# A change to a kernel

A Trainium2 kernel in Tile for eight cores. Each change is traced through the code before it is run; then its result is given, and at the end why.

## The inputs

From the reference program:

~~~python
kernel_name = 'mk_sandwich_d1_jaxref_r4_b7be8c'
~~~

The reference program's inputs, by name, type and shape, before any split over the cores:

~~~text
L0_attn_x: bfloat16 [2, 4096, 256]
L0_attn_W_in: bfloat16 [1024, 256]
L0_attn_W_x: bfloat16 [34, 512]
L0_attn_W_dt: bfloat16 [512, 1]
L0_attn_b_dt: bfloat16 [512]
L0_attn_A_log: bfloat16 [512, 16]
L0_attn_B_bias: bfloat16 [16]
L0_attn_C_bias: bfloat16 [16]
L0_attn_B_norm_w: bfloat16 [16]
L0_attn_C_norm_w: bfloat16 [16]
L0_attn_rope_freqs: bfloat16 [8]
L0_attn_D: bfloat16 [512]
L0_attn_W_out: bfloat16 [256, 512]
L0_ffn_ln1_g: bfloat16 [256]
L0_ffn_ln1_b: bfloat16 [256]
L0_ffn_w1: bfloat16 [1024, 256]
L0_ffn_b1: bfloat16 [1024]
L0_ffn_ln2_g: bfloat16 [1024]
L0_ffn_ln2_b: bfloat16 [1024]
L0_ffn_w2: bfloat16 [256, 1024]
L0_ffn_b2: bfloat16 [256]
~~~

## The kernel

This version passes the check below. Parts that the changes do not touch are left out, as marked.

~~~python
import contextlib
import numpy as np
import concourse.bass as bass
from concourse import mybir
A = mybir.AluOpType
F = mybir.ActivationFunctionType
bf = mybir.dt.bfloat16
f32 = mybir.dt.float32
i32 = mybir.dt.int32
X = mybir.AxisListType.X
ENG = mybir.EngineType
NT = 9
NC = 1088
NP = 1090
SBS = [(0, 6), (6, 9)]
E1B = 7
HEAT = (3, 5)
HALO = [48, 24, 24, 24] + [12] * 12
DECAY = 16.7
PIECES = [(64, 576), (576, 1088), (0, 64)]
def col(t):
    return 0 if t == 0 else 64 + 128 * (t - 1)
def input_shard_spec():
    return {}
def kernel(tc, ins, outs):
    nc = tc.nc
    V, S, G, T = nc.vector, nc.scalar, nc.gpsimd, nc.tensor
# ... lines 28 to 38 left out
    P = es.enter_context(tc.sbuf_pool(name="P", bufs=1))
    DR = es.enter_context(tc.tile_pool(name="DR", bufs=1, space=bass.MemoryType.DRAM))
    QF = es.enter_context(tc.sbuf_pool(name="QF", bufs=1))
    fs = contextlib.ExitStack()
    FP = fs.enter_context(tc.sbuf_pool(name="FP", bufs=1))
    F2 = fs.enter_context(tc.sbuf_pool(name="F2", bufs=3))
    PF = fs.enter_context(tc.psum_pool(name="PF", bufs=7))
    PW = fs.enter_context(tc.psum_pool(name="PW", bufs=1))
    def mm():
        return PF.tile([128, 512], f32, name="mm", tag="mm")
    def mmb():
        return PF.tile([128, 1024], bf, name="mmb", tag="mm")
    xt = P.tile([128, NT, 256], bf, name="xt")
# ... lines 52 to 56 left out
    fl = P.tile([128, 10], f32, name="fl")
    nc.sync.dma_start(out=fl[:], in_=ftab[bass.ds(pid, 1), :, :].rearrange("o p f -> (o p) f"))
    def vec(name, n, pool=P, eng=nc.sync):
        t = pool.tile([128, n], bf, name="v_" + name)
        eng.dma_start(out=t[:], in_=ins[name][:].rearrange("(c p) -> p c", p=128))
        return t
    def bc(name, o, eng=nc.sync):
        a = ins[name][:]
        eng.dma_start(out=o, in_=a.unsqueeze(0).to_broadcast([128, a.shape[0]]))
    Alog = FP.tile([128, 4, 16], bf, name="Alog")
    nc.scalar.dma_start(out=Alog[:], in_=ins["L0_attn_A_log"][:, :].rearrange("(c p) s -> p c s", p=128))
    WinT = FP.tile([128, 2, 1024], bf, name="WinT")
    nc.scalar.dma_start_transpose(WinT[:], ins["L0_attn_W_in"][:, :])
    w1T = FP.tile([128, 2, 1024], bf, name="w1T")
    w2T = FP.tile([128, 8, 256], bf, name="w2T")
    WoT = P.tile([128, 4, 256], bf, name="WoT")
# ... lines 73 to 75 left out
    wxn = FP.tile([34, 512], bf, name="wxn")
    nc.gpsimd.dma_start(out=wxn[:], in_=ins["L0_attn_W_x"][:, :])
    wdt = FP.tile([128, 4], bf, name="wdt")
    nc.gpsimd.dma_start(out=wdt[:], in_=ins["L0_attn_W_dt"][:, :].rearrange("(c p) o -> p (c o)", p=128))
    bdt = vec("L0_attn_b_dt", 4, FP, nc.gpsimd)
    g2 = vec("L0_ffn_ln2_g", 8, FP)
    g1 = vec("L0_ffn_ln1_g", 2, FP)
    be1 = vec("L0_ffn_ln1_b", 2, FP)
    be2 = vec("L0_ffn_ln2_b", 8, FP)
    b1 = vec("L0_ffn_b1", 8, FP)
    bias32 = FP.tile([128, 32], bf, name="bias32")
    nw32 = FP.tile([128, 32], bf, name="nw32")
# ... lines 88 to 91 left out
    frq = FP.tile([128, 8], bf, name="frq")
    bc("L0_attn_rope_freqs", frq[:])
    Dd = vec("L0_attn_D", 4, FP)
    b2b = FP.tile([128, 256], bf, name="b2b")
    bc("L0_ffn_b2", b2b[:])
    ident = P.tile([128, 128], bf, name="ident")
    onesb = P.tile([128, 128], bf, name="onesb")
    V.memset(onesb[:], 1.0)
    G.affine_select(out=ident[:], in_=onesb[:], pattern=[[1, 128]], compare_op=A.is_equal, fill=0.0, base=0, channel_multiplier=-1)
    mhalf = P.tile([128, 32], f32, name="mhalf")
    V.memset(mhalf[:], -0.5)
    phalf = P.tile([128, 32], f32, name="phalf")
    V.memset(phalf[:], 0.5)
    eps5 = P.tile([128, 1], f32, name="eps5")
    V.memset(eps5[:], 1e-5)
    eps10 = P.tile([128, 1], f32, name="eps10")
    V.memset(eps10[:], 1e-10)
    onesf = P.tile([128, 128], f32, name="onesf")
    V.memset(onesf[:], 1.0)
    o512f = FP.tile([128, 128], f32, name="o512f")
    V.memset(o512f[:], 1.0 / 512)
    tri = FP.tile([128, 128], f32, name="tri")
    G.affine_select(out=tri[:], in_=onesf[:], pattern=[[1, 128]], compare_op=A.is_ge, fill=0.0, base=0, channel_multiplier=-1)
    ntop = FP.tile([128, 128], f32, name="ntop")
    V.memset(ntop[:], 0.0)
    V.memset(ntop[0:64, :], -1.0)
    o512 = FP.tile([128, 1], bf, name="o512")
    V.memset(o512[:], 1.0 / 512)
    xz = FP.tile([128, 256], bf, name="xz")
    V.memset(xz[:], 0.0)
    o1024 = P.tile([128, 128], bf, name="o1024")
    V.memset(o1024[:], 1.0 / 1024)
    xp = P.tile([128, 4, NP], bf, name="xp")
    sz = P.tile([128, 4, NP], bf, name="sz")
    dt16 = P.tile([128, 4, NP], bf, name="dt16")
    at = ax = QF.tile([128, 4, NP], bf, name="at", tag="qa")
    rr = QF.tile([128, 4, NP], bf, name="rr", tag="qb")
    rx = QF.tile([128, 4, NP], bf, name="rx", tag="qc")
    G.memset(dt16[:, :, NC:NP], 0.0)
    G.memset(rr[:, :, NC:NP], 0.0)
    mx = FP.tile([128, NT + 1], f32, name="mx")
    V.memset(mx[:, 0:1], 0.0)
    hl = P.tile([128, 64], f32, name="hl")
    V.memset(hl[:], 0.0)
    WxT = FP.tile([128, 4, 34], bf, name="WxT")
    WxB = FP.tile([128, 4, 2, 128], bf, name="WxB")
    wdtf = FP.tile([128, 4], f32, name="wdtf")
    bdtf = FP.tile([128, 4], f32, name="bdtf")
    def rpow(o, i, n, scale, eps, half, pool):
        t = pool.tile([128, 32], f32, name="rpt")
        V.tensor_scalar(t[:, 0:n], i, scale, eps, A.mult, A.add)
        G.tensor_tensor(o, t[:, 0:n], half[:, 0:n], A.pow)
    ms_ = tc.manual_schedule(engines={ENG.Activation, ENG.PE, ENG.Pool})
    ms_.__enter__()
    md_ = tc.manual_schedule(engines={ENG.DVE})
    md_.__enter__()
    warm = PW.tile([128, 512], f32, name="warm", tag="mw")
    for _ in range(22):
        T.matmul(warm[:, 0:256], o1024[:], xz[:], start=True, stop=True)
    Ac = P.tile([128, 64], f32, name="Ac")
    S.activation(Ac[:], Alog[:].rearrange("p c s -> p (c s)"), F.Exp)
    epst = FP.tile([128, 1], f32, name="epst")
    V.memset(epst[:], 1e-5)
    S.preload_act_table(F.Sqrt)
    st = FP.tile([128, NT, 6], f32, name="st")
    mv = FP.tile([128, NT, 2], f32, name="mv")
    sd = FP.tile([128, NT], f32, name="sd")
    rs = FP.tile([128, NT], f32, name="rs")
    xnT = FP.tile([128, 2, NP], bf, name="xnT")
    V.memset(mv[:, 0, :], 1.0)
    def ln_stats(g_):
        for j in g_:
            q = 64 if j == 0 else 128
            V.bn_stats(st[0:q, j, :], xt[0:q, j, :])
            if j != g_[0]:
                i = g_[g_.index(j) - 1]
                q = 64 if i == 0 else 128
                V.bn_aggr(mv[0:q, i, :], st[0:q, i, :])
        q = 64 if g_[-1] == 0 else 128
        V.bn_aggr(mv[0:q, g_[-1], :], st[0:q, g_[-1], :])
    def ln_apply(js):
        p = mmb()
        o = 0
        for j in js:
            q = 64 if j == 0 else 128
            xn = F2.tile([128, 256], bf, name="xn")
            V.tensor_scalar(xn[0:q, :], xt[0:q, j, :], mv[0:q, j, 0:1], rs[0:q, j:j + 1], A.subtract, A.mult)
            for k in range(2):
                T.transpose(p[:, k * 512 + o:k * 512 + o + q], xn[0:q, k * 128:(k + 1) * 128], ident[0:q, 0:q])
            o += q
        pv = p[:].rearrange("p (k c) -> p k c", k=2)[:, :, 0:o]
        S.activation(xnT[:, :, col(js[0]):col(js[0]) + o], pv, F.Identity)
    def proj(e0, a, b):
        n = b - a
        r = []
        if n == 64:
            p = mm()
            for e in range(4):
                for k in range(2):
                    T.matmul(p[:, e * 64:(e + 1) * 64], WinT[:, k, (e0 + e) * 128:(e0 + e + 1) * 128], xnT[:, k, a:b], start=k == 0, stop=k == 1)
            return [p]
        for e in range(4):
            p = mm()
            for k in range(2):
                T.matmul(p[:, 0:n], WinT[:, k, (e0 + e) * 128:(e0 + e + 1) * 128], xnT[:, k, a:b], start=k == 0, stop=k == 1)
            r.append(p)
        return r
    def proj1(e, a, b):
        p = mm()
        for k in range(2):
            T.matmul(p[:, 0:b - a], WinT[:, k, e * 128:(e + 1) * 128], xnT[:, k, a:b], start=k == 0, stop=k == 1)
        return p
    def psilu(ps_, dst, a, b, es_=range(4)):
        if b - a == 64:
            S.activation(dst[:, :, a:b], ps_[0][:, 0:256].rearrange("p (e n) -> p e n", e=4), F.Silu)
            return
        for e in es_:
            S.activation(dst[:, e, a:b], ps_[e][:, 0:b - a], F.Silu)
    def heat(n):
        w = mm()
        for _ in range(n):
            T.matmul(w[:, 0:256], o1024[:], xz[:], start=True, stop=True)
    absw = FP.tile([128, 4], f32, name="absw")
    def abs_sum(w, o):
        for i in range(2):
            V.tensor_reduce(absw[:, o + i:o + i + 1], w[:, i * 1024:(i + 1) * 1024], axis=X, op=A.add, apply_absolute_value=True)
    ln_stats((1, 2, 3, 4))
    S.activation(sd[:, 1:5], mv[:, 1:5, 1], F.Sqrt, bias=epst[:])
    V.bn_stats(st[:, 5, :], xt[:, 5, :])
    V.reciprocal(rs[:, 1:5], sd[:, 1:5])
    ln_apply((1, 2, 3, 4))
    pt = mmb()
# ... lines 224 to 232 left out
    V.tensor_copy(bdtf[:], bdt[:])
    V.reciprocal(rs[:, 5:9], sd[:, 5:9])
    V.reciprocal(rs[:, 0:1], sd[:, 0:1])
    V.tensor_scalar(rs[0:64, 0:1], rs[0:64, 0:1], fl[0:64, 1:2], None, A.mult)
    psilu(px0, xp, *PIECES[0], es_=(0, 1))
# ... lines 238 to 247 left out
    W1g = P.tile([128, 2, 1024], bf, name="W1g")
    W2c = P.tile([128, 8, 257], bf, name="W2c")
    b1p = P.tile([128, 8], f32, name="b1p")
    cbc = P.tile([128, 256], f32, name="cbc")
    m1s = P.tile([128, 2], f32, name="m1s")
    t1 = FP.tile([128, 2, 1024], bf, name="t1")
    t2 = P.tile([128, 8, 256], bf, name="t2")
    w2x = FP.tile([128, 8, 256], bf, name="w2x")
    thr = FP.tile([128, 4], f32, name="thr")
    diagD = P.tile([128, 4, 128], bf, name="diagD")
    def pw():
        return PW.tile([128, 512], f32, name="mw", tag="mw")
    def flat(t):
        return t[:].rearrange("p a b -> p (a b)")
    def tern(src, tmp, tn, idx, eng=V):
        eng.tensor_scalar(tmp, src, thr[:, 2 + idx:3 + idx], None, A.is_lt)
        eng.tensor_scalar(tn, src, thr[:, idx:idx + 1], None, A.is_gt)
        eng.tensor_tensor(tn, tn, tmp, A.subtract)
    be2b = FP.tile([128, 8, 128], bf, name="be2b")
    g2f = P.tile([128, 8], f32, name="g2f")
    Ddf = P.tile([128, 4], f32, name="Ddf")
    g1f = FP.tile([128, 2], f32, name="g1f")
    G.tensor_copy(be2b[:], be2[:].unsqueeze(2).to_broadcast([128, 8, 128]))
    psilu(proj(0, *PIECES[2]), xp, *PIECES[2])
    th = FP.tile([128, NC], f32, name="th")
    lam = P.tile([128, NC], bf, name="lam")
    acc = FP.tile([128, 8], f32, name="acc")
    frqf = FP.tile([128, 8], f32, name="frqf")
    RT = P.tile([128, NT, 34], bf, name="RT")
    bn = FP.tile([128, NT, 32], f32, name="bn")
    sq = FP.tile([128, NT, 32], f32, name="sq")
    ms = FP.tile([128, 2 * NT], f32, name="ms")
    r2 = FP.tile([128, 2 * NT], f32, name="r2")
    lb = lam[:].unsqueeze(1)
    def products(a, b, la, lz, eng):
        eng.tensor_tensor(at[:, :, a:b], dt16[:, :, a:b], lb[:, :, a:b].to_broadcast([128, 4, b - a]), A.mult)
        eng.tensor_tensor(rr[:, :, a:b], dt16[:, :, a:b], at[:, :, a:b], A.subtract)
    def products2(a, b, la, lz, eng):
        eng.tensor_tensor(rx[:, :, la:lz], rr[:, :, la + 1:lz + 1], xp[:, :, la:lz], A.mult)
        eng.tensor_tensor(ax[:, :, a:b], at[:, :, a:b], xp[:, :, a:b], A.mult)
    def gates(k, a, b):
        pl = mm()
        for c in range(4):
            T.matmul(pl[:, 0:b - a], WxB[:, c, 1, :], xp[:, c, a:b], start=c == 0, stop=c == 3)
        S.activation(th[:, a:b], pl[:, 0:b - a], F.Tanh, scale=0.5)
        pd = mm()
        for c in range(4):
            T.matmul(pd[:, 0:b - a], WxB[:, c, 0, :], xp[:, c, a:b], start=c == 0, stop=c == 3)
        return pd
    pds = [gates(0, *PIECES[0])]
    V.tensor_copy(Ddf[:], Dd[:])
    V.tensor_copy(g1f[:], g1[:])
    p = pw()
    T.matmul(p[:, 0:4], onesf[:], absw[:], start=True, stop=True)
    V.tensor_reduce(m1s[:], p[:, 0:4].rearrange("p (a b) -> p a b", b=2), axis=X, op=A.add)
    V.tensor_scalar(m1s[:], m1s[:], 1.0 / 262144, 1e-5, A.mult, A.max)
    V.tensor_scalar(thr[:, 0:2], m1s[:], 0.5, None, A.mult)
    V.tensor_scalar(thr[:, 2:4], m1s[:], -0.5, None, A.mult)
    V.tensor_scalar(g2f[:], g2[:], m1s[:, 1:2], None, A.mult)
    V.memset(W2c[:, :, 256:257], 1.0)
    rm1 = FP.tile([128, 1], f32, name="rm1")
    V.reciprocal(rm1[:], m1s[:, 0:1])
    tern(flat(w2T)[:, 0:1024], flat(w2x)[:, 0:1024], flat(t2)[:, 0:1024], 1, G)
    V.tensor_scalar(lam[:, 64:576], th[:, 64:576], 0.5, 0.5, A.mult, A.add)
# ... lines 312 to 314 left out
    for i, (a, b) in enumerate(PIECES):
        for c in range(4):
            S.activation(dt16[:, c, a:b], pds[i][:, 0:b - a], F.Softplus, scale=wdtf[:, c:c + 1], bias=bdtf[:, c:c + 1], **({"accum_out": acc[:, i * 4 + c:i * 4 + c + 1]} if i < 2 else {}))
    S.activation(frqf[:], frq[:], F.Softplus)
    ps = mm()
# ... lines 320 to 327 left out
    V.tensor_reduce(ms[:], sq[:].rearrange("p j (b s) -> p (j b) s", b=2), axis=X, op=A.add)
    rpow(r2[:], ms[:], 2 * NT, 1.0 / 16, float(np.finfo(np.float32).eps), mhalf, F2)
    V.tensor_tensor(bn[:], bn[:], nw32[:].unsqueeze(1).to_broadcast([128, NT, 32]), A.mult)
    pz = proj(4, *PIECES[0])
# ... lines 332 to 335 left out
    accr = FP.tile([128, 1], f32, name="accr")
    V.tensor_reduce(accr[:], acc[:], axis=X, op=A.add)
    ptot = PW.tile([128, 512], f32, name="mw", tag="mw")
# ... lines 339 to 343 left out
    win = FP.tile([128, 3, 4], f32, name="win")
    wa = FP.tile([128, 4, 16], f32, name="wa")
    worst = FP.tile([128, 1], f32, name="worst")
    isbad = FP.tile([128, 1], f32, name="isbad")
    badi = P.tile([1, 1], i32, name="badi")
# ... lines 349 to 354 left out
    tot = P.tile([128, 1], f32, name="tot")
    V.tensor_copy(tot[:], ptot[:, 0:1])
    tots = P.tile([128, 8, 1], f32, name="tots")
# ... lines 358 to 365 left out
    md = FP.tile([128, NT], f32, name="md")
# ... lines 367 to 370 left out
    pc = PW.tile([128, 512], f32, name="mw", tag="mw")
# ... lines 372 to 381 left out
    MG = float(1.5 * 2 ** 23)
    dg = P.tile([128, NT, 17, 128], bf, name="dg")
    def exact_state():
        FB = ff.enter_context(tc.sbuf_pool(name="FB", bufs=1))
        G_ = FB.tile([128, 64], f32, name="fG")
        cum0 = FB.tile([128, 1], f32, name="fcum")
        first = FB.tile([128, 1], f32, name="ffirst")
# ... lines 389 to 392 left out
        with tc.For_i(0, (me % 4) * 16, 1) as i:
            B1 = 65
            xb = FB.tile([128, 256], bf, name="fx")
            nc.sync.dma_start(out=xb[0:B1, :], in_=x[bass.ds(nc.s_assert_within((me - me % 4) * 1024 + i * 64, 0, 7104), B1), :])
            fst = FB.tile([128, 6], f32, name="fst")
            fmv = FB.tile([128, 2], f32, name="fmv")
            fr = FB.tile([128, 1], f32, name="fr")
            V.bn_stats(fst[0:B1, :], xb[0:B1, :])
            V.bn_aggr(fmv[0:B1, :], fst[0:B1, :])
            S.activation(fr[0:B1, :], fmv[0:B1, 1:2], F.Sqrt, bias=epst[0:B1, :])
            V.reciprocal(fr[0:B1, :], fr[0:B1, :])
            fxn = FB.tile([128, 256], bf, name="fxn")
            V.tensor_scalar(fxn[0:B1, :], xb[0:B1, :], fmv[0:B1, 0:1], fr[0:B1, :], A.subtract, A.mult)
# ... lines 406 to 408 left out
            fxT = FB.tile([128, 2, 128], bf, name="fxT")
# ... lines 410 to 414 left out
            fxp = FB.tile([128, 4, 128], bf, name="fxp")
# ... lines 416 to 420 left out
            fla = FB.tile([128, 128], f32, name="fla")
            S.activation(fla[:, 0:B1], p[:, 128:128 + B1], F.Tanh, scale=0.5)
            V.tensor_scalar(fla[:, 0:B1], fla[:, 0:B1], 0.5, 0.5, A.mult, A.add)
            V.tensor_tensor(fla[:, 0:1], fla[:, 0:1], first[:], A.max)
            V.memset(first[:], 0.0)
            fdt = FB.tile([128, 4, 128], bf, name="fdt")
            for c in range(4):
                S.activation(fdt[:, c, 0:B1], p[:, 0:B1], F.Softplus, scale=wdtf[:, c:c + 1], bias=bdtf[:, c:c + 1])
            fat = FB.tile([128, 4, 128], bf, name="fat")
            frr = FB.tile([128, 4, 128], bf, name="frr")
# ... lines 431 to 433 left out
            frx = FB.tile([128, 4, 64], bf, name="frx")
# ... lines 435 to 439 left out
            fwT = FB.tile([64, 512], bf, name="fwT")
# ... lines 441 to 446 left out
            fmd = FB.tile([64, 1], f32, name="fmd")
            V.tensor_copy(fmd[:], p[0:64, 16:17])
            fb = FB.tile([64, 16], f32, name="fb")
# ... lines 450 to 453 left out
            fcu = FB.tile([64, 1], f32, name="fcu")
            V.tensor_tensor(fcu[:], p[0:64, 0:1], cum0[0:64, :], A.add)
            V.tensor_tensor(cum0[:], cum0[:], p[:, 1:2], A.add)
            fsq = FB.tile([64, 16], f32, name="fsq")
            fms = FB.tile([64, 1], f32, name="fms")
            V.tensor_tensor(fsq[:], fb[:], fb[:], A.mult)
            V.tensor_reduce(fms[:], fsq[:], axis=X, op=A.add)
            V.tensor_scalar(fms[:], fms[:], 1.0 / 16, float(np.finfo(np.float32).eps), A.mult, A.add)
            G.tensor_tensor(fms[:], fms[:], mhalf[0:64, 0:1], A.pow)
            V.scalar_tensor_tensor(fb[:], fb[:], fms[:], nw32[0:64, 0:16], A.mult, A.mult)
            fan = FB.tile([64, 2, 8], f32, name="fan")
            fkk = FB.tile([64, 2, 8], f32, name="fkk")
            fsc = FB.tile([64, 2, 8], f32, name="fsc")
# ... lines 467 to 469 left out
            V.tensor_tensor(fan[:], fan[:], fkk[:], A.subtract)
            S.activation(fsc[:], fan[:], F.Sin, scale=float(2 * np.pi * (1 - 2e-7)))
            fq = [FB.tile([64, 8], f32, name=f"fq{t}") for t in range(4)]
            f2 = fb[:].rearrange("p (s t) -> p s t", t=2)
# ... lines 474 to 477 left out
            fR = FB.tile([64, 16], bf, name="fR")
# ... lines 479 to 481 left out
            fdg = FB.tile([64, 16, 64], bf, name="fdg")
            G.affine_select(out=fdg[:], in_=fR[:].unsqueeze(2).to_broadcast([64, 16, 64]), pattern=[[0, 16], [1, 64]], compare_op=A.is_equal, fill=0.0, base=0, channel_multiplier=-1)
            for c in range(4):
                fg = FB.tile([128, 16, 64], bf, name="fg")
                for h in range(2):
                    p = mm()
                    for s in range(8):
                        k = c * 16 + h * 8 + s
                        T.matmul(p[:, s * 64:(s + 1) * 64], fwT[:, c * 128:(c + 1) * 128], fdg[:, h * 8 + s, :], start=True, stop=True)
                        fE = FB.tile([128, 64], f32, name="fE")
                        S.activation(fE[:], fdt[:, c, 0:64], F.Exp, scale=Ac[:, k:k + 1])
                        V.tensor_tensor_scan(fg[:, h * 8 + s, :], fE[:], p[:, s * 64:(s + 1) * 64], G_[:, k:k + 1], A.mult, A.add)
                V.tensor_copy(G_[:, c * 16:(c + 1) * 16], fg[:, :, 63])
# ... lines 495 to 502 left out
    pmk = FP.tile([128, 8], f32, name="pmk")
    V.tensor_tensor(pmk[:], fl[:, 2:10], tots[:].rearrange("p r o -> p (r o)"), A.mult)
    off = FP.tile([128, 1], f32, name="off")
    V.tensor_reduce(off[:], pmk[:], axis=X, op=A.add)
    ang = FP.tile([128, 2, NT, 8], f32, name="ang")
    kk = FP.tile([128, 2, NT, 8], f32, name="kk")
# ... lines 509 to 512 left out
    wT = P.tile([128, NT, 512], bf, name="wT")
    rT = P.tile([128, NT, 512], bf, name="rT")
    def wt(j, p):
        q = 64 if j == 0 else 128
        js = slice(col(j), col(j) + q)
        for c in range(4):
            T.matmul(p[0:q, c * 128:(c + 1) * 128], ax[:, c, js], ident[:], start=True, stop=False)
            T.matmul(p[0:q, c * 128:(c + 1) * 128], rx[:, c, js], ident[:], start=False, stop=True)
        S.activation(wT[0:q, j, :], p[0:q, :], F.Identity)
    def rt(js, p):
        for i, j in enumerate(js):
            for c in range(4):
                T.transpose(p[:, i * 512 + c * 128:i * 512 + (c + 1) * 128], rx[:, c, col(j):col(j) + 128], ident[:])
        S.activation(rT[:, js[0]:js[0] + len(js), :].rearrange("p j d -> p (j d)"), p[:, 0:len(js) * 512], F.Identity)
    sc = FP.tile([128, 2, NT, 8], f32, name="sc")
    S.preload_act_table(F.Sin)
    S.activation(sc[:], ang[:], F.Sin, scale=float(2 * np.pi * (1 - 2e-7)))
    S.preload_act_table(F.Exp)
    for j in (1, 2, 3, 4, 5, 0):
# ... lines 532 to 534 left out
    cb = FP.tile([128, NT, 16], f32, name="cb")
# ... lines 536 to 538 left out
    m1 = FP.tile([128, NT, 2, 8], f32, name="m1")
    m2 = FP.tile([128, NT, 2, 8], f32, name="m2")
    m3 = FP.tile([128, NT, 2, 8], f32, name="m3")
    m4 = FP.tile([128, NT, 2, 8], f32, name="m4")
# ... lines 543 to 556 left out
    def diag(j, s0, s1):
        G.affine_select(out=dg[:, j, s0:s1, :], in_=RT[:, j, s0:s1].unsqueeze(2).to_broadcast([128, s1 - s0, 128]), pattern=[[0, s1 - s0], [1, 128]], compare_op=A.is_equal, fill=0.0, base=0, channel_multiplier=-1)
# ... lines 559 to 563 left out
    cbr = FP.tile([128, NT], f32, name="cbr")
# ... lines 565 to 572 left out
    cdr = DR.tile([16, 1024], bf, name="cdr")
    ct = FP.tile([16, 1024], bf, name="ct")
# ... lines 575 to 579 left out
    V.scalar_tensor_tensor(b1p[:], b1[:], rm1[:], cb1[:, 0:8], A.mult, A.add)
    V.scalar_tensor_tensor(cbc[:], cb1[:, 256:512], m1s[:, 1:2], b2b[:], A.mult, A.add)
    for s0, s1 in ((4, 8), (8, 12), (12, 17)):
        for j in range(SBS[0][1]):
# ... lines 584 to 586 left out
    Q = es.enter_context(tc.sbuf_pool(name="Q", bufs=1, reuse_waits="tile"))
    R2 = es.enter_context(tc.sbuf_pool(name="R2", bufs=2, reuse_waits="tile"))
    R3 = es.enter_context(tc.sbuf_pool(name="R3", bufs=3, reuse_waits="tile"))
    PY = es.enter_context(tc.psum_pool(name="PY", bufs=1, reuse_waits="tile"))
    PS = es.enter_context(tc.psum_pool(name="PS", bufs=2, reuse_waits="tile"))
    vs = contextlib.ExitStack()
    RE = [vs.enter_context(tc.sbuf_pool(name="RE", bufs=4, reuse_waits="tile")), None]
    PV = [vs.enter_context(tc.psum_pool(name="PV", bufs=2, reuse_waits="tile")), None]
    W0 = col(SBS[0][1])
    def banks(a, b):
        r = []
        while a < b:
            e = min(b, (a // 512 + 1) * 512)
            r.append((a, e))
            a = e
        return r
    YG = [None, None]
    pend = []
    class Block:
# ... lines 606 to 622 left out
        def load_c(self, s0):
            c = self.Cb[s0] = R2.tile([128, 4, W0 - 64], bf, name="Cb", bufs=5)
            a = self.c0 + self.m0 - 64
            nc.sync.dma_start(out=c[:, :, 0:self.nm], in_=cdr[s0:s0 + 4, a:a + self.nm].unsqueeze(0).to_broadcast([128, 4, self.nm]))
        def accumulate(self, i):
# ... lines 628 to 630 left out
            def part(*ss):
                y = self.ys[c]
                for s in ss:
                    for a, b in banks(0, nm):
                        T.matmul(y[:, a:b], ident[:], g[:, s, m0 + a:m0 + b], start=False, stop=s0 + s == 15)
            def first():
                y = self.ys[c] = PY.tile([128, 1024], f32, name="y")
                for a, b in banks(0, nm):
                    T.matmul(y[:, a:b], diagD[:, c, :], xp[:, c, c0 + m0 + a:c0 + m0 + b], start=True, stop=False)
            def second():
                y = self.ys[c]
                for j in range(self.ta, self.t1):
                    a = col(j) - c0 - m0
                    T.matmul(y[:, a:a + 128], rT[:, j, c * 128:(c + 1) * 128], dg[:, j, 16, :], start=False, stop=False)
            def done():
                self.gs.pop(i)
                V.tensor_tensor(YG[self.bi][:, c, 0:nm], self.ys[c][:, 0:nm], sz[:, c, c0 + m0:self.c1], A.mult)
            if s0 == 0:
                return [[first], [second, lambda: part(0)], [lambda: part(1)], [lambda: part(2, 3)]]
            if s0 == 12 and self.bi == 0:
                return [[], [lambda: part(0)], [lambda: part(1)], [lambda: part(2, 3), lambda: pend.append(done)]]
            if s0 == 12:
                return [[lambda: part(0)], [lambda: part(1)], [lambda: part(2)], [lambda: part(3), lambda: pend.append(done)]]
            if self.bi == 0:
                return [[], [lambda: part(0)], [lambda: part(1)], [lambda: part(2, 3)]]
            return [[lambda k=k: part(k)] for k in range(4)]
        def decay(self, k):
            bi, n = self.bi, self.n
            for t in range(self.made, self.made if self.hold else min(k + 1 + (2 if bi == 0 else E1B - 2), 64)):
                b0 = 64 - HALO[t % 16] if bi == 0 else 0
                if bi == 0:
                    E = RE[0].tile([128, W0], f32, name="E")
                else:
                    E = RE[1].tile([128, n], f32, name="E1")
                S.activation(E[:, b0:n], dt16[:, t // 16, self.c0 + b0:self.c1], F.Exp, scale=Ac[:, t:t + 1])
                self.es[t] = E
                self.made = t + 1
            return self.es.pop(k)
        def values(self, k):
            bi, c0, c, s = self.bi, self.c0, k // 16, k % 16
            cs_ = slice(c * 128, (c + 1) * 128)
            vo = 64 if bi == 0 else 0
            v = self.vs[k] = PV[bi].tile([128, 1024 if bi == 0 else 512], f32, name="v")
# ... lines 674 to 683 left out
        def group(self, i, mid, slot):
# ... lines 685 to 690 left out
            g = self.gs[i] = R3.tile([128, 4, W0], bf, name="g")
            for s in range(s0, s0 + 4):
# ... lines 693 to 697 left out
                E = self.decay(k)
# ... lines 699 to 704 left out
            if bi == 1 and i < 14:
                return
            if bi == 0:
                V.tensor_copy(hl[:, c * 16 + s0:c * 16 + s0 + 4], g[:, :, n - 1])
# ... lines 709 to 711 left out
    def tail(bi):
        yg = YG[bi]
        t0, t1 = SBS[bi]
        t0 = max(t0, 1)
        nt = t1 - t0
        npad = nt * 128
        N0 = SBS[0][1] - 1
        def small(name, *shape):
            return R2.tile([128] + list(shape), f32, name=name)
        def mm():
            return PS.tile([128, 512], f32, name="mm", tag="mm")
        xu = QF.tile([128, 2, N0, 256], f32, name="xu", tag="qb")
        x1, u = xu[:, 0], xu[:, 1]
        xm = QF.tile([128, 2, N0 * 256], bf, name="xm", tag="qc")
        x2T, mine = xm[:, 0].rearrange("p (k c) -> p k c", k=2), xm[:, 1].rearrange("p (j c) -> p j c", j=N0)
        st = small("tst", N0, 6)
        mv = small("tmv", N0, 2)
        rs = small("trs", N0)
        st2 = small("tst2", N0, 6)
        mv2 = small("tmv2", N0, 2)
        rsb = small("trsb", N0)
        nb = small("nb", N0)
        xns = R2.tile([128, N0, 256], bf, name="xns", bufs=1)
        pairs = [(j0, min(j0 + 2, nt)) for j0 in range(0, nt, 2)]
        pp = {}
        def s1(j0, j1):
            p = pp[j0] = mm()
            for j in range(j0, j1):
                o = (j - j0) * 256
                for c in range(4 if bi == 0 else 3):
                    T.matmul(p[:, o:o + 256], yg[:, c, j * 128:(j + 1) * 128], WoT[:, c, :], start=c == 0 and (bi == 0 or j == j0), stop=c == 3)
        def s1b(j0, j1):
            for j in range(j0, j1):
                o = (j - j0) * 256
                T.matmul(pp[j0][:, o:o + 256], yg[:, 3, j * 128:(j + 1) * 128], WoT[:, 3, :], start=False, stop=j == j1 - 1)
        def s2(j0, j1):
            p = pp[j0]
            for j in range(j0, j1):
                o = (j - j0) * 256
                V.bn_stats(st[:, j, :], p[:, o:o + 256])
            for j in range(j0, j1):
                V.bn_aggr(mv[:, j, :], st[:, j, :])
            if bi == 0:
                rpow(rs[:, j0:j1], mv[:, j0:j1, 1], j1 - j0, 1.0, 1e-5, mhalf, R2)
                return
            S.activation(rs[:, j0:j1], mv[:, j0:j1, 1], F.Sqrt, bias=eps5[:])
        def s3(j0, j1):
            p = pp.pop(j0)
            if bi:
                V.reciprocal(rs[:, j0:j1], rs[:, j0:j1])
            for j in range(j0, j1):
                o = (j - j0) * 256
                V.scalar_tensor_tensor(x1[:, j, :], p[:, o:o + 256], rs[:, j:j + 1], xt[:, t0 + j, :], A.mult, A.add)
            if bi == 0:
                s3b(j0, j1)
        def s3b(j0, j1):
            for j in range(j0, j1):
                V.bn_stats(st2[:, j, :], x1[:, j, :])
            for j in range(j0, j1):
                V.bn_aggr(mv2[:, j, :], st2[:, j, :])
            if bi and j0 == 0:
                S.activation(rsb[:, j0:j1], mv2[:, j0:j1, 1], F.Sqrt, scale=1.0 + 1e-5, bias=eps10[:])
            else:
                rpow(rsb[:, j0:j1], mv2[:, j0:j1, 1], j1 - j0, 1.0 + 1e-5, 1e-10, mhalf, R2)
            V.tensor_tensor(sm[:, 8, j0:j1], mv[:, j0:j1, 0], rs[:, j0:j1], A.mult)
        def s4(j0, j1):
            if bi == 0:
                V.scalar_tensor_tensor(nb[:, j0:j1], mv2[:, j0:j1, 0], -1.0, rsb[:, j0:j1], A.mult, A.mult)
        def s5(j0, j1):
            for j in range(j0, j1):
                if bi:
                    V.tensor_scalar(xns[:, j, :], x1[:, j, :], mv2[:, j, 0:1], rsb[:, j:j + 1], A.subtract, A.mult)
                else:
                    S.activation(xns[:, j, :], x1[:, j, :], F.Identity, scale=rsb[:, j:j + 1], bias=nb[:, j:j + 1])
        def s6(j0, j1):
            p = PS.tile([128, 1024], bf, name="mmb", tag="mm")
            n = (j1 - j0) * 128
            for j in range(j0, j1):
                for k in range(2):
                    T.transpose(p[:, k * 256 + (j - j0) * 128:k * 256 + (j - j0 + 1) * 128], xns[:, j, k * 128:(k + 1) * 128], ident[:])
            S.activation(x2T[:, :, j0 * 128:j1 * 128], p[:, 0:512].rearrange("p (k c) -> p k c", k=2)[:, :, 0:n], F.Identity)
        sm = R2.tile([128, 10, N0], f32, name="sm")
        def s7(j0, j1):
            for j in range(j0, j1):
                G.tensor_scalar(x1[:, j, :], x1[:, j, :], sm[:, 8, j:j + 1], None, A.subtract)
        def vv():
            return PV[1].tile([128, 512], f32, name="v")
        if bi == 0:
            order = list(zip((0, 1, 3, 5, 6, 8, 9), [s1, s2, s3, s4, s5, s6, s7]))[::-1]
            for t in range(len(pairs) + 9):
                for d, f in order:
                    if 0 <= t - d < len(pairs):
                        f(*pairs[t - d])
                yield
        else:
            for pr in pairs:
                s1(*pr)
            yield
            for pr in pairs:
                s1b(*pr)
            w = vv()
            def warm_up(n):
                for _ in range(n):
                    T.matmul(w[:], ident[:], wT[:, 1, :], start=True, stop=True)
            warm_up(18)
            for pr in pairs:
                s2(*pr)
            s3(*pairs[0])
            s3b(*pairs[0])
            S.preload_act_table(F.Gelu)
            s3(*pairs[1])
            V.reciprocal(rsb[:, 0:2], rsb[:, 0:2])
            s5(*pairs[0])
            s6(*pairs[0])
            warm_up(3)
            s3b(*pairs[1])
            s5(*pairs[1])
        a = QF.tile([128, 8, N0 * 130], bf, name="a", tag="qa")
        TW = 128 if bi == 0 else 130
        if bi:
            for j in range(nt):
                G.memset(a[:, :, j * TW + 128:j * TW + 129], 1.0)
        jk = R2.tile([128, 128], bf, name="jk")
        sq = R2.tile([128, 256], bf, name="sq", bufs=1)
        mv3 = small("mv3", N0, 2)
        st3 = small("st3", N0, 6)
        pf, pg = {}, {}
        def f1(j0, j1):
            n = (j1 - j0) * 128
            w = 512 // n
            js = slice(j0 * 128, j1 * 128)
            for h in range(0, 8, w):
                p = mm() if bi == 0 or h else vv()
                T.matmul(p[:], b1q[:], sel[:, h:h + w].unsqueeze(2).to_broadcast([128, w, n]), start=True, stop=False)
                for m in range(w):
                    for k in range(2):
                        T.matmul(p[:, m * n:(m + 1) * n], W1g[:, k, (h + m) * 128:(h + m + 1) * 128], x2T[:, k, js], start=False, stop=k == 1 and m == w - 1)
                S.activation(a[:, h:h + w, j0 * TW:j0 * TW + n], p[:].rearrange("p (m c) -> p m c", m=w), F.Gelu, scale=m1s[:, 0:1])
                if w == 2 and h == 2:
                    yield
        def f1_m(j0, j1, *ms):
            js = slice(j0 * 128, j1 * 128)
            for m in ms:
                p = vv() if m % 2 else mm()
                for k in range(2):
                    T.matmul(p[:, 0:(j1 - j0) * 128], W1g[:, k, m * 128:(m + 1) * 128], x2T[:, k, js], start=k == 0, stop=k == 1)
                S.activation(a[:, m, j0 * TW:j1 * TW].rearrange("p (j c) -> p j c", c=TW)[:, :, 0:128], p[:, 0:(j1 - j0) * 128].rearrange("p (j c) -> p j c", c=128), F.Gelu, scale=m1s[:, 0:1], bias=b1m[:, m:m + 1])
        def f2(j):
            p = pf[j] = mm()
            js = slice(j * 128, (j + 1) * 128)
            for m in range(8):
                T.matmul(p[:, 0:257], a[:, m, js], W2c[:, m, :], start=m == 0, stop=m == 7)
            for m in range(8):
                T.matmul(p[:, 384:512], a[:, m, js], a[:, m, js], start=m == 0, stop=m == 7)
        def g2(j):
            p = pg[j] = mm()
            for m in range(8):
                T.matmul(p[:, 0:129], a[:, m, j * TW:j * TW + 128], a[:, m, j * TW:j * TW + 129], start=m == 0, stop=m == 7)
            p = pf[j] = vv()
            for m in range(8):
                T.matmul(p[:, 0:256], a[:, m, j * TW:j * TW + 128], W2c[:, m, 0:256], start=m == 0, stop=m == 7)
        def g3(j):
            p = pg.pop(j)
            V.tensor_scalar(sm[:, 0, j:j + 1], p[:, 128:129], -1.0 / 1024 ** 2, None, A.mult)
            V.scalar_tensor_tensor(jk[:], p[:, 0:128], 1.0 / 1024, ident[:], A.mult, A.mult, accum_out=sm[:, 1, j:j + 1])
            V.scalar_tensor_tensor(sm[:, 3, j:j + 1], p[:, 128:129], sm[:, 0, j:j + 1], sm[:, 1, j:j + 1], A.mult, A.add)
            V.tensor_scalar(sm[:, 3, j:j + 1], sm[:, 3, j:j + 1], 0.0, 1e-5, A.max, A.add)
            if j:
                S.activation(sm[:, 4, j:j + 1], sm[:, 3, j:j + 1], F.Sqrt)
            else:
                G.tensor_tensor(sm[:, 4, j:j + 1], sm[:, 3, j:j + 1], phalf[:, 0:1], A.pow)
            G.tensor_scalar(sm[:, 2, j:j + 1], sm[:, 3, j:j + 1], 1e-5, None, A.mult)
        def g4(j):
            p = pf.pop(j)
            V.scalar_tensor_tensor(u[:, j, :], cbc[:], sm[:, 4, j:j + 1], p[:, 0:256], A.mult, A.add)
            S.activation(sq[:], u[:, j, :], F.Square, accum_out=sm[:, 5, j:j + 1])
            S.activation(sm[:, 6, j:j + 1], sm[:, 5, j:j + 1], F.Sqrt, scale=1.0 / 256, bias=sm[:, 2, j:j + 1])
        def f3(j):
            p = pf[j]
            V.tensor_scalar(sm[:, 0, j:j + 1], p[:, 256:257], -1.0 / 1024 ** 2, None, A.mult)
            V.scalar_tensor_tensor(jk[:], p[:, 384:512], 1.0 / 1024, ident[:], A.mult, A.mult, accum_out=sm[:, 1, j:j + 1])
            V.scalar_tensor_tensor(sm[:, 3, j:j + 1], p[:, 256:257], sm[:, 0, j:j + 1], sm[:, 1, j:j + 1], A.mult, A.add)
            V.tensor_scalar(sm[:, 3, j:j + 1], sm[:, 3, j:j + 1], 0.0, 1e-5, A.max, A.add)
            G.tensor_tensor(sm[:, 4, j:j + 1], sm[:, 3, j:j + 1], phalf[:, 0:1], A.pow)
        def f4(j):
            p = pf.pop(j)
            V.scalar_tensor_tensor(u[:, j, :], cbc[:], sm[:, 4, j:j + 1], p[:, 0:256], A.mult, A.add)
            V.bn_stats(st3[:, j, :], u[:, j, :])
            V.bn_aggr(mv3[:, j, :], st3[:, j, :])
            V.scalar_tensor_tensor(sm[:, 5, j:j + 1], sm[:, 3, j:j + 1], 1e-5, mv3[:, j, 1:2], A.mult, A.add)
            G.tensor_tensor(sm[:, 6, j:j + 1], sm[:, 5, j:j + 1], mhalf[:, 0:1], A.pow)
        def f5(j):
            V.scalar_tensor_tensor(mine[:, j, :], u[:, j, :], sm[:, 6, j:j + 1], x1[:, j, :], A.mult, A.add)
        if bi == 0:
            ready = []
            for j0, j1 in pairs:
                blocks[1].hold = True
                yield from f1(j0, j1)
                blocks[1].hold = False
                yield
                for j in ready:
                    f5(j)
                ready = list(range(j0, j1))
                yield
                yield
                f2(j0)
                yield
                yield
                f3(j0)
                if j0 + 1 < j1:
                    f2(j0 + 1)
                yield
                yield
                yield
                f4(j0)
                if j0 + 1 < j1:
                    f3(j0 + 1)
                    yield
                    yield
                    yield
                    f4(j0 + 1)
            for _ in range(3):
                yield
            for j in ready:
                f5(j)
            for _ in range(4):
                yield
            every = DR.tile([8, nt, 128, 256], bf, name="every")
            dst = every[:].rearrange("r j p d -> p r j d")
            with tc.collective(replica_groups=[list(range(8))], shared_outs=[every[:]], sems=1) as cc:
                (recv,) = cc.sems
                cc.remote_dma_broadcast_einops(dst, mine[:, 0:nt, :], remote_sem=recv, repeat="R p j d -> S p R j d")
                for _ in range(2):
                    yield
                cc.wait_inc(recv, 16, acquire=[every[:]])
            nc.sync.dma_start(out=out.rearrange("(r j p) d -> r (j p d)", r=8, p=128)[:, (t0 - 1) * 32768:(t1 - 1) * 32768], in_=every[:].rearrange("r j p d -> r (j p d)"))
            yield
        else:
            ov = out.rearrange("(r j p) d -> p r j d", r=8, p=128)[:, :, t0 - 1:t1 - 1, :]
            dst = dg[:, 0:3].rearrange("p j s c -> p (j s c)")[:, 0:2048 * nt].rearrange("p (j r d) -> p j r d", r=8, j=nt)
            with tc.collective(replica_groups=[list(range(8))], shared_outs=[dst], sems=nt) as cc:
                def f6(j):
                    V.reciprocal(sm[:, 6, j:j + 1], sm[:, 6, j:j + 1])
                    f5(j)
                    cc.remote_dma_broadcast_einops(dst[:, j], mine[:, j, :], remote_sem=cc.sems[j], repeat="R p d -> S p R d")
                f1_m(*pairs[0], 0, 1)
                s6(*pairs[1])
                f1_m(*pairs[0], *range(2, 8))
                for pr in pairs:
                    s7(*pr)
                for pr in pairs[1:]:
                    for _ in f1(*pr):
                        pass
                S.preload_act_table(F.Sqrt)
                for j in range(nt):
                    g2(j)
                for f, j in ((g3, 0), (g4, 0), (g3, 1), (g4, 1), (f6, 0), (g3, 2), (f6, 1), (g4, 2), (f6, 2)):
                    f(j)
                for j in range(nt):
                    cc.wait_inc(cc.sems[j], 16, acquire=[dst[:, j]])
            for j in range(nt):
                nc.sync.dma_start(out=ov[:, :, j, :], in_=dst[:, j])
    def l_diag():
        for c in range(4):
            S.activation(diagD[:, c, :], ident[:], F.Identity, scale=Ddf[:, c:c + 1])
    rm = P.tile([128, 10], f32, name="rm")
    def l_w2():
        for m in range(8):
            S.activation(t2[:, m, :], t2[:, m, :], F.Identity, scale=g2f[:, m:m + 1], accum_out=rm[:, m:m + 1])
        G.tensor_scalar(rm[:, 0:8], rm[:, 0:8], -1.0 / 256, None, A.mult)
    nmw = P.tile([128, 256], bf, name="nmw")
    def l_mean():
        p = PS.tile([128, 512], f32, name="mm", tag="mm")
        for m in range(8):
            T.matmul(p[:, 0:256], o1024[:], t2[:, m, :], start=m == 0, stop=m == 7)
        S.activation(nmw[:], p[:, 0:256], F.Identity, scale=-1.0, accum_out=rm[:, 8:9])
        G.tensor_scalar(rm[:, 8:9], rm[:, 8:9], -1.0 / 256, None, A.mult)
        G.tensor_tensor(rm[:, 0:8], rm[:, 0:8], rm[:, 8:9].to_broadcast([128, 8]), A.add)
        S.activation(cbc[:], cbc[:], F.Identity, accum_out=rm[:, 9:10])
        G.tensor_scalar(rm[:, 9:10], rm[:, 9:10], 1.0 / 256, None, A.mult)
        G.tensor_scalar(cbc[:], cbc[:], rm[:, 9:10], None, A.subtract)
    def l_w2c(m):
        p = PS.tile([128, 512], f32, name="mm", tag="mm")
        for i in range(2):
            T.matmul(p[:, i * 256:(i + 1) * 256], ident[:], t2[:, m + i, :], start=True, stop=False)
            T.matmul(p[:, i * 256:(i + 1) * 256], ident[:], nmw[:], start=False, stop=True)
        for i in range(2):
            S.activation(W2c[:, m + i, 0:256], p[:, i * 256:(i + 1) * 256], F.Identity, bias=rm[:, m + i:m + i + 1])
    def mmq(dt_=f32):
        return PS.tile([128, 512 if dt_ is f32 else 1024], dt_, name="mmq", tag="mm")
    late = {q: [] for q in range(16)}
    late[0] = [l_diag, lambda: rt((1, 2), mmq(bf))]
    late[1] = [lambda: rt((3, 4), mmq(bf)), lambda: rt((5,), mmq(bf))]
    b1h = P.tile([128, 16], bf, name="b1h")
    b1q = P.tile([128, 128], bf, name="b1q")
    sel = P.tile([128, 8], bf, name="sel")
    b1m = P.tile([128, 8], f32, name="b1m")
    def l_b1():
        G.tensor_scalar(b1m[:], b1p[:], m1s[:, 0:1], None, A.mult)
        G.tensor_copy(b1h[:, 0:8], b1p[:])
        G.tensor_tensor(b1h[:, 8:16], b1p[:], b1h[:, 0:8], A.subtract)
        G.memset(b1q[:], 0.0)
        G.memset(sel[:], 0.0)
        G.tensor_tensor(sel[0:16, :], ident[0:16, 0:8], ident[0:16, 8:16], A.add)
    def l_b1q():
        p = mmq(bf)
        T.transpose(p[0:16, 0:128], b1h[:], ident[:])
        S.activation(b1q[0:16, :], p[0:16, 0:128], F.Identity)
    late[2].append(l_b1)
    late[9].append(l_b1q)
    late[3].append(l_w2)
    late[4].append(l_mean)
    for m in range(0, 8, 2):
        late[5 + m // 2].append(lambda m=m: l_w2c(m))
    prod = []
    def late_mul(out, x0, x1):
        return lambda: G.tensor_tensor(out, x0, x1, A.mult)
    e0, e1 = col(SBS[1][0]), NC
    for h in range(2):
        hs = slice(2 * h, 2 * h + 2)
        prod.append(late_mul(at[:, hs, e0 + 1:e1], dt16[:, hs, e0 + 1:e1], lb[:, :, e0 + 1:e1].to_broadcast([128, 2, e1 - e0 - 1])))
        prod.append(lambda hs=hs: G.tensor_tensor(rr[:, hs, e0 + 1:e1], dt16[:, hs, e0 + 1:e1], at[:, hs, e0 + 1:e1], A.subtract))
        prod.append(late_mul(rx[:, hs, e0:e1], rr[:, hs, e0 + 1:e1 + 1], xp[:, hs, e0:e1]))
        prod.append(late_mul(ax[:, hs, e0 + 1:e1], at[:, hs, e0 + 1:e1], xp[:, hs, e0 + 1:e1]))
    for q, f in enumerate(prod):
        late[3 + q].append(f)
    for i, j in enumerate(range(*SBS[1])):
        late[12 + i].append(lambda j=j: wt(j, mmq()))
    RTf = P.tile([128, 3, 17], f32, name="RTf")
    late[0].append(lambda: G.tensor_copy(RTf[:], RT[:, SBS[1][0]:, 0:17]))
    def adiag(i):
        j, s_ = i // 17, i % 17
        S.activation(dg[:, SBS[1][0] + j, s_, :], ident[:], F.Identity, scale=RTf[:, j, s_:s_ + 1])
    ad = list(range(51))
    late[14].append(lambda: rt((6, 7), mmq(bf)))
    late[15].append(lambda: rt((8,), mmq(bf)))
    blocks = [Block(0), Block(1)]
    YG[0] = Q.tile([128, 4, col(SBS[0][1]) - 64], bf, name="yg0")
    YG[1] = Q.tile([128, 4, NC - col(SBS[1][0])], bf, name="yg1")
    with contextlib.nullcontext():
        side = [iter(())]
        def slot():
            next(side[0], None)
        todo = []
        for q in range(32):
            blk, i = blocks[q // 16], q % 16
            if q == 16:
                vs.close()
                RE[1] = es.enter_context(tc.sbuf_pool(name="RE1", bufs=E1B, reuse_waits="tile"))
                PV[1] = es.enter_context(tc.psum_pool(name="PV1", bufs=4, reuse_waits="tile"))
            if q >= 2:
                todo += blocks[(q - 2) // 16].accumulate((q - 2) % 16)
            def mid(k):
                while pend:
                    pend.pop(0)()
                if ad and q >= 2:
                    adiag(ad.pop(0))
                for _ in range(2 if q >= 18 and k == 0 else 1):
                    if todo:
                        for f in todo.pop(0):
                            f()
                if q == 18 and k == 0:
                    side[0] = tail(0)
            blk.group(i, mid, slot)
            for f in late.get(q, ()):
                f()
        for _ in side[0]:
            pass
        todo += blocks[1].accumulate(14)
        todo[-1].append(lambda: last.append(tail(1)))
        todo[-1].append(lambda: next(last[0]))
# ... lines 1083 to 1091 left out
        with tc.manual_schedule(engines={ENG.DVE}):
            for _ in last[0]:
                pass
    ms_.__exit__(None, None, None)
    es.close()
~~~

## The check

Each version is built for the chip and then run in the instruction-level simulator with its race detector on. The run must end, and the outputs must be finite and agree with the reference within bounds. A version can fail by a data race, a semaphore race, a deadlock, NaN or inf, wrong values, a read of memory that it has not written, or a refusal by the build. The simulator fills memory that was never written with NaN and refuses most reads of bytes that still belong to an earlier tile. Tile gives a tile its slot at its first write; tiles of one tag take their slots in the order in which the code first writes them, while other ready work may be reordered; a deadlock over slots is found when the kernel is built.

## Change 1, to the kernel above

~~~diff
--- before.py
+++ after.py
@@ -836,17 +836,17 @@
         mv3 = small("mv3", N0, 2)
         st3 = small("st3", N0, 6)
         pf, pg = {}, {}
-        def f1(j0, j1):
+        def f1(j0, j1, hs=range(8)):
             n = (j1 - j0) * 128
             w = 512 // n
             js = slice(j0 * 128, j1 * 128)
-            for h in range(0, 8, w):
-                p = mm() if bi == 0 or h else vv()
+            for h in hs[::w]:
+                p = mm() if bi == 0 or h % 4 else vv()
                 T.matmul(p[:], b1q[:], sel[:, h:h + w].unsqueeze(2).to_broadcast([128, w, n]), start=True, stop=False)
                 for m in range(w):
                     for k in range(2):
                         T.matmul(p[:, m * n:(m + 1) * n], W1g[:, k, (h + m) * 128:(h + m + 1) * 128], x2T[:, k, js], start=False, stop=k == 1 and m == w - 1)
-                S.activation(a[:, h:h + w, j0 * TW:j0 * TW + n], p[:].rearrange("p (m c) -> p m c", m=w), F.Gelu, scale=m1s[:, 0:1])
+                S.activation(a[:, h:h + w, j0 * TW:j1 * TW].rearrange("p m (j c) -> p m j c", c=TW)[:, :, :, 0:128], p[:].rearrange("p (m j c) -> p m j c", m=w, c=128), F.Gelu, scale=m1s[:, 0:1])
                 if w == 2 and h == 2:
                     yield
         def f1_m(j0, j1, *ms):
@@ -884,6 +884,12 @@
         def g4(j):
             p = pf.pop(j)
             V.scalar_tensor_tensor(u[:, j, :], cbc[:], sm[:, 4, j:j + 1], p[:, 0:256], A.mult, A.add)
+            if j == 0:
+                V.bn_stats(st3[:, j, :], u[:, j, :])
+                V.bn_aggr(mv3[:, j, :], st3[:, j, :])
+                V.tensor_tensor(sm[:, 5, j:j + 1], sm[:, 2, j:j + 1], mv3[:, j, 1:2], A.add)
+                G.tensor_tensor(sm[:, 6, j:j + 1], sm[:, 5, j:j + 1], mhalf[:, 0:1], A.pow)
+                return
             S.activation(sq[:], u[:, j, :], F.Square, accum_out=sm[:, 5, j:j + 1])
             S.activation(sm[:, 6, j:j + 1], sm[:, 5, j:j + 1], F.Sqrt, scale=1.0 / 256, bias=sm[:, 2, j:j + 1])
         def f3(j):
@@ -951,21 +957,25 @@
             dst = dg[:, 0:3].rearrange("p j s c -> p (j s c)")[:, 0:2048 * nt].rearrange("p (j r d) -> p j r d", r=8, j=nt)
             with tc.collective(replica_groups=[list(range(8))], shared_outs=[dst], sems=nt) as cc:
                 def f6(j):
-                    V.reciprocal(sm[:, 6, j:j + 1], sm[:, 6, j:j + 1])
+                    if j:
+                        V.reciprocal(sm[:, 6, j:j + 1], sm[:, 6, j:j + 1])
                     f5(j)
                     cc.remote_dma_broadcast_einops(dst[:, j], mine[:, j, :], remote_sem=cc.sems[j], repeat="R p d -> S p R d")
                 f1_m(*pairs[0], 0, 1)
                 s6(*pairs[1])
-                f1_m(*pairs[0], *range(2, 8))
+                for _ in f1(*pairs[0], range(2, 8)):
+                    pass
                 for pr in pairs:
                     s7(*pr)
-                for pr in pairs[1:]:
-                    for _ in f1(*pr):
-                        pass
+                for _ in f1(*pairs[1], range(4)):
+                    pass
+                g2(0)
+                for _ in f1(*pairs[1], range(4, 8)):
+                    pass
                 S.preload_act_table(F.Sqrt)
-                for j in range(nt):
+                for j in range(1, nt):
                     g2(j)
-                for f, j in ((g3, 0), (g4, 0), (g3, 1), (g4, 1), (f6, 0), (g3, 2), (f6, 1), (g4, 2), (f6, 2)):
+                for f, j in ((g3, 0), (g4, 0), (g3, 1), (f6, 0), (g4, 1), (g3, 2), (f6, 1), (g4, 2), (f6, 2)):
                     f(j)
                 for j in range(nt):
                     cc.wait_inc(cc.sems[j], 16, acquire=[dst[:, j]])
~~~

### Trace

1. The diff, hunk by hunk.
 - `f1` gains `hs=range(8)`, loops over `hs[::w]`, picks `vv()` for `bi == 1` when `h % 4 == 0`, and writes `a` through a 4-dim view with stride `TW`. It touches tags `mm` (pool PS, 2 slots) and `v` (pool PV1, 4 slots), and tile `a`.
 - `g4` gains a `j == 0` branch writing `st3`, `mv3`, `sm[:, 5]`, `sm[:, 6]` with VectorE and GpSimd, then returning.
 - `f6` skips the reciprocal for `j == 0`.
 - In the tail(1) sequence, `f1` replaces `f1_m` for m 2..7, `f1(*pairs[1])` is split around `g2(0)`, and `(f6, 0)` moves ahead of `(g4, 1)`.

2. Shapes in `f1` for `tail(1)`. `SBS[1] = (6, 9)` gives nt = 3, pairs (0,2) and (2,3), N0 = 5, TW = 130; `a` is [128, 8, 650].
 - First call, (0,2): n = 256, w = 2, and `range(2, 8)[::2]` is 2, 4, 6. The output is `a[:, 2:4, 0:260]` split as j = 2, c = 130 and cut to 128: [128, 2, 2, 128]. The input is 512 = 2·2·128. They agree.
 - Pair (2,3): n = 128, w = 4; `range(4)[::4]` is 0 and `range(4, 8)[::4]` is 4. The output is `a[:, 0:4, 260:390]`, j = 1, giving [128, 4, 1, 128]; the input is 4·1·128. They agree.
 - Each has a partition dim plus three free dims, and each bank is 512 fp32, so the operands fit the 4-D pattern.

3. Does the view overwrite the column of ones? `G.memset(a[:, :, j * TW + 128:j * TW + 129], 1.0)` fills columns 128, 258 and 388. The cut `[:, :, :, 0:128]` writes 0..127, 130..257 and 260..387. No overlap, and `g2` still reads 1.0 there. The old contiguous `j0 * TW + n` form would have covered column 128 for a pair; the new view avoids that.

4. Is `tail(0)` disturbed? With bi = 0, TW = 128 and the default `hs`, pair (0,2) runs h = 0, 2, 4, 6 and pair (4,5) runs 0, 4. `bi == 0` selects `mm()` every time. The view with c = 128 names the same bytes as before, and the `yield` at `w == 2 and h == 2` stays. In `tail(1)` that yield is met at h = 2 and consumed by `for _ in f1(...): pass`.

5. Is the bias the same for m = 2..7? `f1_m` gave Gelu(m1s·Wx + b1m), with `b1m` = b1p·m1s. `f1` first adds `b1q` times `sel`. Row r of `b1q` holds column r of `b1h` (high part 0..7, remainder 8..15), and `sel` has ones at r = m and r = m + 8, so the bank receives b1p split in two bf16 parts. `scale=m1s[:, 0:1]` then yields m1s·(Wx + b1p). Equal within rounding. `b1q` and `sel` were written in late groups 2 and 9, long before.

6. PSUM accumulation in the w = 2 bank. The first matmul, `start=True`, covers all 512 columns and sets their bits; the next four, `start=False`, add into columns 0:256 and 256:512. The Trainium skill, in "PSUM — Partial Sum Buffer", states that a matmul without first_mm adds where the bit is set. There is one opening matmul per bank, so no second clear damages the sum.

7. Can the slots lock? PE and ScalarE follow written order.
 - Tag `mm`: pp[0], pp[2], s6(0), f1_m m=0, s6(1), h2, h6, pg[0], pg[1], pg[2]. With two slots, pg[0] needs h2's Gelu and pg[1] needs h6's Gelu; both come earlier on ScalarE. pg[2] needs `g3(0)` done reading pg[0]; `g3(0)` needs only pg[0].
 - Tag `v`: w, m=1, pair-0 h4, pair-1 h0, pf[0], pair-1 h4, pf[1], pf[2]. With four slots, pf[0] takes w's slot, free after `warm_up(3)`; pair-1 h4 takes that of m=1; pf[1] that of pair-0 h4; pf[2] that of pair-1 h0. The last three are released by Gelus standing before `preload_act_table(F.Sqrt)`, and none of those waits on a later matmul. No cycle appears.

8. Does the earlier `g2(0)` read complete data? It reads `a[:, m, 0:129]` for m 0..7: m 0, 1 from `f1_m`, m 2..7 from `f1(*pairs[0], range(2, 8))`, column 128 from the memset. All are written earlier in program order, and Tile tracks the read-after-write. The following `f1(*pairs[1], range(4, 8))` writes columns 260..387, disjoint from it. `x2T` columns 0:256 come from `s6(*pairs[0])`, before.

9. The new `g4(0)`. `u[:, 0, :]` is written, then read by `bn_stats` over 256 elements; `st3[:, 0, :]` and `mv3[:, 0, :]` are written before being read, and both tiles exist in `tail(1)` under those names (R2, two slots, one per tail). `sm[:, 2, 0:1]` is written by GpSimd in `g3(0)`. The tensor_tensor takes two fp32 [128, 1] SBUF operands on all 128 partitions, so both start in quadrant 0. GpSimd's `pow` reads SBUF only. Operands are legal.

10. Is the value equal? The old path was 1/sqrt(sumsq/256 + sm2). The new one is (var + sm2)^-0.5. `l_mean` and `l_w2c` remove the row mean from W2c and `cbc`, so u has mean near 0 and var matches sumsq/256; `f4` already uses this variance form. The power is already the reciprocal, so `if j:` rightly skips `V.reciprocal`. For j = 1, 2 the old pair remains, and Sqrt is preloaded after the last Gelu.

11. Cross-engine order after moving `f6(0)`. GpSimd: pow sm4, sm2, pow sm6, then `g3(1)`'s sm2. VectorE: `g3(0)`, `g4(0)`, `g3(1)`, `f5(0)`, `g4(1)`. `f5(0)` waits for pow sm6, which waits for sm5 on VectorE, earlier. `g3(1)`'s GpSimd op waits on VectorE ops preceding `f5(0)`. ScalarE's Sqrt for `g3(1)` waits on VectorE's sm3; Square in `g4(1)` waits for u(1), after `f5(0)`. Every wait points backwards. `f5(0)` also reads `x1`, finished by `s7` earlier on GpSimd.

12. Collective. Sends remain j = 0, 1, 2, each with its own `cc.sems[j]` and a single `wait_inc` of 16. `mine[:, 0, :]` is sent after `f5(0)` writes it. Nothing new shares a semaphore. The unprinted parts of `group`, `values` and `accumulate` are untouched.

13. Weighing: no fault was met. The riskiest new access is the strided Gelu write into `a` beside the ones column, closed by the `0:128` cut under TW = 130; next is the un-inverted `sm[:, 6, 0]`, closed by the `if j:` guard together with `mhalf`. The forecast is that the version passes.

Verdict before the run: it passes the check (chance of passing: 92 in 100).

### Result

The version passed the check.

## Why change 1 passed

A near version read memory that it had not written, or went out of bounds:

~~~text
concourse.bass_interp.WorkerFailure: Worker process crashed during simulation: 1 (exit code 1), 2 (exit code 1), 4 (exit code 1), 5 (exit code 1), 6 (exit code 1), 7 (exit code 1), 8 (exit code 1)
Worker 1 raised RuntimeError: Attempt to read data for sbuf tensor a_3936 (id: 424) accessed memory that's potentially conflicting with
- a_3041 (line 829, id: 361)
(The other workers' errors are in this exception's `raised`, and on stderr.)
~~~

From that version to this one:

~~~diff
--- before.py
+++ after.py
@@ -847,5 +847,5 @@
                     for k in range(2):
                         T.matmul(p[:, m * n:(m + 1) * n], W1g[:, k, (h + m) * 128:(h + m + 1) * 128], x2T[:, k, js], start=False, stop=k == 1 and m == w - 1)
-                S.activation(a[:, h:h + w, j0 * TW:j0 * TW + n], p[:].rearrange("p (m c) -> p m c", m=w), F.Gelu, scale=m1s[:, 0:1])
+                S.activation(a[:, h:h + w, j0 * TW:j1 * TW].rearrange("p m (j c) -> p m j c", c=TW)[:, :, :, 0:128], p[:].rearrange("p (m j c) -> p m j c", m=w, c=128), F.Gelu, scale=m1s[:, 0:1])
                 if w == 2 and h == 2:
                     yield
~~~

The change was most exposed in `f1`, which now serves `f1(*pairs[0], range(2, 8))`, a two-tile pair in `tail(1)`, where `TW` is 130.

The near version wrote `a[:, h:h + w, j0 * TW:j0 * TW + n]`. With j0 = 0 and n = 256 that fills columns 0..255 for m = 2..7. Token tile 1 must occupy 130..257, so 256 and 257 were left unwritten. `g2(1)` reads `a[:, m, 130:258]` and `a[:, m, 130:259]`. The bytes still belonged to the earlier tile of tag `qa`, `tail(0)`'s `a`. The message names `a_3936` conflicting with `a_3041`; it does not name the instruction, so `g2(1)` at m = 2 is the likely reader. The contiguous write also shifted tile 1 by two columns and replaced the ones in column 128 for those m, a value fault that the run stopped too early to report.

The strided view with `c=TW`, cut to `0:128`, writes 0..127 and 130..257 and leaves 128 and 258 to the memset. Columns 129 and 259 stay unwritten, but no `g2` reads them. In the kernel before the change, `f1_m` protected this pair: it already used the strided view, and `f1` ran in `tail(1)` only on the one-tile pair.

The rule comes from the stated check and the message: most reads of bytes still held by an earlier tile are refused.

On a chip. No chip run of this version is shown, and a pass in the simulator leaves that open.

The trace in hindsight. The forecast was right. Steps 2 and 3 decided it: they give the view's shape as [128, 2, 2, 128] and its columns as 0..127 and 130..257, with the ones kept at 128, 258 and 388. Step 3 named the old form's damage to column 128 but not columns 256 and 257, which the contiguous write leaves unwritten and which `g2(1)` reads. Recounted: two `mm` slots put pg[0], pg[1] and pg[2] behind h2, h6 and pg[0]; four `v` slots put pf[0], pair-1 h4, pf[1] and pf[2] behind w, m=1, pair-0 h4 and pair-1 h0. The pass settles that these slots do not deadlock, and that the earlier `f6(0)` and the power form of `g4(0)` are accepted.

To carry over. When a helper that wrote one 128-column tile is reused for a pair in a buffer with padded tile stride, list the columns written per tile against those its readers take, both for columns left unwritten and for padding overwritten.
